# A change to a kernel

A Trainium2 kernel in raw Bass. Each change is traced through the code before it is run; then its result is given, and at the end why.

## The inputs

From the reference program:

~~~python
kernel_name = 'mk_conv_seq_d4_conv_nchw16_r4_045031'
~~~

The reference program's inputs, by name, type and shape:

~~~text
x: float32 [16, 16, 32, 32]
L0_conv_pn_g: float32 [1024]
L0_conv_pn_b: float32 [1024]
L0_conv_Wqk_p: float32 [1024, 2048]
L0_conv_Wv_p: float32 [1024, 1024]
L0_conv_conv_p_w: float32 [128, 1, 3, 3]
L0_conv_conv_p_b: float32 [128]
L0_conv_Wout_p: float32 [1024, 1024]
L0_conv_pln_g: float32 [1024]
L0_conv_pln_b: float32 [1024]
L0_conv_Wqk_w: float32 [1024, 2048]
L0_conv_wn_g: float32 [16384]
L0_conv_wn_b: float32 [16384]
L0_conv_Wv_w: float32 [16384, 1024]
L0_conv_conv_w_w: float32 [128, 1, 3, 3]
L0_conv_conv_w_b: float32 [128]
L0_conv_Wout_w: float32 [1024, 16384]
L1_conv_w1: float32 [16, 16, 3, 3]
L1_conv_b1: float32 [16]
L1_conv_w2: float32 [16, 16, 3, 3]
L1_conv_b2: float32 [16]
L2_conv_w1: float32 [16, 16, 3, 3]
L2_conv_b1: float32 [16]
L2_conv_w2: float32 [16, 16, 3, 3]
L2_conv_b2: float32 [16]
L3_conv_alpha_param: float32 []
L3_conv_beta_param: float32 []
~~~

## The kernel

This version passes the check below. Parts that the changes do not touch are left out, as marked.

~~~python
from contextlib import ExitStack
import concourse.bass as bass
from concourse import mybir
F32 = mybir.dt.float32
FR = mybir.dt.float32r
ALU = mybir.AluOpType
ACT = mybir.ActivationFunctionType
AX = mybir.AxisListType
P = 128
B, C, S = 16, 16, 32
HEADS = 8
PS = 8
PPW = S // PS
TOK = B * PPW * PPW
PD = PS * PS * C
WD = S * S * C
DH = PD // HEADS
KC = PD // P
TT = TOK // P
NBLK = TT * HEADS
BL = B // TT
G = 4
RG = S // G
WP = S + 2
ROWF = WP * B
ROW = S * B
NSLOT = 4
SLOTF = KC * 1024
PREFIX = ["q", "V0", "V1", "k", "V2", "V3", "V4", "v", "V5", "V6", "V7", "wq", "wk", "o"]
NV = WD // P // KC
NO = WD // 1024
V_FIRST = 8
STEPS = 10
NCH = 4
CC = C // NCH
HALF = ROW // 2
SLOTS = STEPS * NCH
LOOP_FROM = NCH + 3
LOOPS = (SLOTS + 1 - LOOP_FROM) // NCH
LOOP_END = LOOP_FROM + NCH * LOOPS
LN_EPS, D_EPS, DT = 1e-5, 1e-6, 0.01
LN2 = 0.6931471805599453
NCONV = 4
WB = 8
WAVES = S // WB
NPIECE = 4
QUAD = 32
def columns(w, layer):
    return (0 if w == 0 else WB * w - 1 - layer), (S if w == WAVES - 1 else WB * (w + 1) - 1 - layer)
def convs_after(s):
    if s == NO - 1:
        return [(WAVES - 1, layer) for layer in range(NCONV)]
    return [(w, s - G + 1 - G * w) for w in range(WAVES - 1) if 0 <= s - G + 1 - G * w < NCONV]
def halo_rows(eng, copy, shifts, w, layer, source, waits, halo_sem):
    a_, b_ = columns(w, layer)
    src, halo = source
    at = slice(a_ * B, b_ * B)
    cols = lambda part, g0, g1, dw: src[part, g0:g1, a_ + dw:b_ + dw, :].rearrange("p g w b -> p g (w b)")
    for semaphore, count in waits:
        eng.wait_ge(semaphore, count)
    for dw in shifts:
        copy(halo[dw * QUAD:(dw + 1) * QUAD, 1:G, at], cols(slice(P - QUAD, P), 0, G - 1, dw)).then_inc(halo_sem, 1)
    for n, dw in enumerate(shifts):
        eng.wait_ge(halo_sem, (w * NCONV + layer) * 2 * len(shifts) + n + 1)
        copy(halo[dw * QUAD:dw * QUAD + C, 0:G - 1, at], cols(slice(0, C), 1, G, dw)).then_inc(halo_sem, 1)
def pairs_done(w, layer, h):
    return (w * NCONV // 2 + layer // 2) * 2 + h + 1
PARAMS = [("pn_g", KC), ("pn_b", KC), ("pln_g", KC), ("pln_b", KC), ("wn_g", P), ("wn_b", P),
          ("cp_w", 9), ("cp_b", 1), ("cw_w", KC), ("cw_b", KC), ("conv_b", NCONV), ("alpha", 1), ("beta", 1),
          ("ident", P), ("mask", P), ("pool", P)]
COL, _at = {}, 0
for _n, _w in PARAMS:
    COL[_n] = (_at, _at + _w)
    _at += _w
NPARAM = _at
UX = ((1, "SV"), (-1, "-SV"))
UY = ((0, "2DV"), (1, "DV"), (-1, "DV"))
UXY = ((2, "DS"), (1, "2DS"), (-1, "-2DS"), (-2, "-DS"))
UYY = ((0, "6DD"), (1, "4DD"), (-1, "4DD"), (2, "DD"), (-2, "DD"))
UXX = ((0, "-2SS"), (2, "SS"), (-2, "SS"))
MATS = ["SV", "-SV", "DV", "2DV", "SS", "-2SS", "DS", "2DS", "-2DS", "-DS", "DD", "4DD", "6DD"]
NF = (S - 2) * B
EDGE_BANK = (3, 4, 0, 1)
NVM = 2 * len(MATS) * P
def build(nc, x_patch, x_window, x_conv, params, wqk_p, wv_p, wout_p, wqk_w, wv_w, wout_w,
          conv_band, conv_halo, vmats, edge, out):
    with ExitStack() as ctx:
        def sb(name, cols):
            return ctx.enter_context(nc.sbuf_tensor(name, [P, cols], F32))
        def sem(name):
            return ctx.enter_context(nc.semaphore(name))
        with ExitStack() as shared:
            vmr = shared.enter_context(nc.sbuf_tensor("vmr", [P, NVM], FR))
            u_parts = shared.enter_context(nc.sbuf_tensor("u_parts", [P, 2 * NCH * ROWF], FR))
        ring = sb("ring", NSLOT * SLOTF)
        prm = sb("prm", NPARAM)
# ... lines 97 to 100 left out
        reg_b = sb("reg_b", 2048)
# ... lines 102 to 107 left out
        bank = ctx.enter_context(nc.psum_tensor("bank", [P, 8, 512], F32))
        def par(name):
            a, b = COL[name]
            return prm[:, a:b]
# ... lines 112 to 128 left out
        at = [0]
        def sm(cols):
            at[0] += cols
            return small[:, at[0] - cols:at[0]]
        rstd_p, patch_part, patch_part2 = (reg_c[:, n * TOK:(n + 1) * TOK] for n in range(1, 4))
        wsum, wsq_sum, wrstd, pl_sum, pl_sq_sum, pl_rstd = (sm(B) for _ in range(6))
        pl = sm(KC * B)
        pl_sq = reg_f[:, 0:KC * B]
        pln = sm(KC * 2 * B)
        negmax, psum_exp, pinv = sm(NBLK), sm(NBLK), sm(NBLK)
        logit, lmax, wexp, wwt, omd, fct, line, ds, nds = (sm(2) for _ in range(9))
        eps_ln = sm(1)
        dst = sm(TOK // 4)
        wft = sm(KC * 2 * B)
        ld_patch, ld_prm, ld_win, ld_img = sem("ld_patch"), sem("ld_prm"), sem("ld_win"), sem("ld_img")
        ld_slot = [sem(f"ld_slot{r}") for r in range(NSLOT)]
        ld_band, ld_vm = sem("ld_band"), sem("ld_vm")
        pe = {n: sem("pe_" + n) for n in (
            "slot_used", "patch_mean", "patch_var", "win_mean", "pool", "win_var", "pl_mean", "pl_var", "qkv",
            "scores", "vt", "pt", "attn", "out", "ds", "conv", "fld1", "fld2", "edge", "chunk")}
        ve = {n: sem("ve_" + n) for n in (
            "order", "consts", "patch_part", "patch_centred", "fl", "win_sums", "win_centred", "win_sq_sums", "xw", "pl_sums",
            "pl_sq_sums", "pln", "negmax", "prob", "pf", "dsl", "stage", "conv", "bank_turn", "img",
            "clip1", "clip2", "num", "slope", "outer", "cross", "kh", "cliph", "diff", "clipd", "u", "pad", "fin", "halo", "u_in")}
        ac = {n: sem("ac_" + n) for n in (
            "order", "patch_sq", "patch_std", "fl", "win_sq", "win_std", "pl_std", "qkv", "vt", "exp", "pt", "rows",
            "wwk", "wv", "conv", "p2", "sqr", "lnw", "psq", "w15", "lnd", "inv", "beta", "x3", "hi", "halo", "u_in")}
        po = {n: sem("po_" + n) for n in ("zero", "stat", "bandz", "pick", "vm", "padz", "lo", "cxy", "m", "absum", "hn")}
        ld_last, st_out = [sem(f"ld_last{n}") for n in range(NPIECE)], sem("st_out")
        block = ctx.enter_context(nc.Block())
        stat = reg_e
        STATF = KC * B + B
        stat_v = [reg_e[:, 1024 + m * STATF:1024 + (m + 1) * STATF] for m in range(4)]
        CB = (RG + 2) * C
        bands = reg_c[:, 0:3 * NCONV * CB].rearrange("p (m n) -> p m n", n=CB)
        hmats = xw[:, 0:2 * NCONV * P].rearrange("p (m n) -> p m n", n=P)
        halo_of = {0: reg_e[:, :].rearrange("p (g n) -> p g n", g=G), 1: reg_f[:, :].rearrange("p (g n) -> p g n", g=G)}
        def halo_source(layer):
            return (xa4, halo_of[0]) if layer % 2 == 0 else (xb4, halo_of[1])
        def halo_waits(w, layer):
            if layer == 0:
                return [(ve["stage"], G * (w + 1)), (po["zero"], 4)]
            before = ve if layer % 2 == 0 else ac
            return [(before["conv"], pairs_done(w, layer - 1, 1))]
        la = [NVM + 2 * NCH * ROWF]
        def arena(cols):
            la[0] += cols
            return ring[:, la[0] - cols:la[0]]
        u = [reg_a[:, x * ROWF:(x + 1) * ROWF] for x in range(3)] + [reg_g[:, 0:ROWF]]
        u3 = lambda c: u[c].rearrange("p (w b) -> p w b", b=B)
        x3 = arena(NCH * ROW).rearrange("p (x n) -> p x n", x=NCH)
        edge_m = arena(P)
        dual = lambda cols: [arena(cols) for _ in range(2)]
        u_hi = [u_parts[:, c * ROWF:(c + 1) * ROWF] for c in range(NCH)]
        u_lo = [u_parts[:, (NCH + c) * ROWF:(NCH + c + 1) * ROWF] for c in range(NCH)]
        u_in = lambda c: u[c][:, B:(S + 1) * B]
        u_half = lambda c, half: u[c][:, B + half * HALF:B + (half + 1) * HALF]
        vm = ring[:, la[0]:la[0] + NVM]
        fld = dual(5 * NF)
        p2, cxy, mxy, slope = dual(NF), dual(NF), dual(NF), dual(NF)
        ab, abs_ = dual(2 * NF), dual(NF)
        num = dual(2 * NF)
        lnw, den = dual(NF), dual(2 * NF)
        kh = dual(2 * NF)
        hb, dif = ([reg_b[:, n * NF:(n + 1) * NF] for n in ns] for ns in ((0, 1), (2, 3)))
        assert la[0] <= NSLOT * SLOTF
        def bank_set(q):
            return 5 - 5 * q
        def fields_in(q, n, m=1):
            return bank[:, bank_set(q) + n:bank_set(q) + n + m, 0:NF]
        def mat(name, first):
            n = MATS.index(name) + (0 if first else len(MATS))
            return vmr[:, n * P:(n + 1) * P]
        def slot_ready(eng, k):
            eng.wait_ge(ld_slot[k % NSLOT], 16 * (k // NSLOT + 1))
        k0 = len(PREFIX)
        k1 = k0 + NV - V_FIRST
        U_PREFIX = V_FIRST + 2
        U_V = U_PREFIX + NV - V_FIRST
        U_ALL = U_V + NO
# ... lines 209 to 218 left out
        def _(sp):
            sp.dma_start(reg_a[:, :], x_patch).then_inc(ld_patch, 16)
            sp.dma_start(xw[:, 0:P * B], x_window).then_inc(ld_win, 16)
            vslot = 0
            for k, kind in enumerate(PREFIX + ["V"] * NSLOT):
                if k >= NSLOT:
                    sp.wait_ge(*released[k - NSLOT])
                if kind in ("q", "k"):
                    n0 = 0 if kind == "q" else PD
                    src = wqk_p.rearrange("(p k) n -> p k n", k=KC)[:, :, n0:n0 + PD]
                elif kind == "v":
                    src = wv_p.rearrange("(p k) n -> p k n", k=KC)
                elif kind == "o":
                    src = wout_p.rearrange("(h d) n -> d h n", d=DH)
                elif kind in ("wq", "wk"):
                    src = wqk_w[("wq", "wk").index(kind)].rearrange("p (k n) -> p k n", k=KC)
                else:
                    src = wv_w[vslot].rearrange("p (k n) -> p k n", k=KC)
                    vslot += 1
                sp.dma_start(slot[k % NSLOT], src).then_inc(ld_slot[k % NSLOT], 16)
            with sp.Fori(1, (NV - V_FIRST) // NSLOT) as i:
                for m in range(NSLOT):
                    sp.wait_ge(pe["slot_used"], i * NSLOT + (U_PREFIX + m - NSLOT + 1))
                    r = (k0 + m) % NSLOT
                    sp.dma_start(ring[:, r * SLOTF:(r + 1) * SLOTF], wv_w[i * NSLOT + (V_FIRST + m)]).then_inc(ld_slot[r], 16)
            with sp.Fori(0, NO // NSLOT - 1) as i:
                for m in range(NSLOT):
                    sp.wait_ge(pe["slot_used"], i * NSLOT + (U_V + m - NSLOT + 1))
                    r = (k1 + m) % NSLOT
                    sp.dma_start(ring[:, r * SLOTF:(r + 1) * SLOTF], wout_w[i * NSLOT + m]).then_inc(ld_slot[r], 16)
            for s_ in range(NO - NSLOT, NO):
                sp.wait_ge(pe["slot_used"], U_V + s_ - NSLOT + 1)
                r = (k1 + s_) % NSLOT
                if s_ < NO - 1:
                    sp.dma_start(ring[:, r * SLOTF:(r + 1) * SLOTF], wout_w[s_]).then_inc(ld_slot[r], 16)
            for n in range(NPIECE):
                sp.dma_start(ring[:, r * SLOTF + n * SLOTF // NPIECE:r * SLOTF + (n + 1) * SLOTF // NPIECE],
                             wout_w[NO - 1, :, n * SLOTF // NPIECE:(n + 1) * SLOTF // NPIECE]).then_inc(ld_last[n], 16)
            sp.wait_ge(pe["slot_used"], U_ALL)
            sp.dma_start(vm, vmats).then_inc(ld_vm, 16)
            sp.dma_start(edge_m, edge).then_inc(ld_vm, 16)
            for x in range(NCH):
                sp.wait_ge(ve["fin"], x + 1)
                sp.dma_start(out[x * P:(x + 1) * P, :], x3[:, x, :]).then_inc(st_out, 16)
            sp.wait_ge(st_out, 16 * NCH)
        @block.tensor
        def _(te):
            def used(ins):
                ins.then_inc(pe["slot_used"], 1)
            def all_sum(dst, src, ready, value, signal):
                te.wait_ge(ready, value)
                te.matmul(dst, ones[:, :], src, start=True, stop=True).then_inc(pe[signal], 1)
            def project_t(k, first, between=None):
                slot_ready(te, k)
                for h in range(HEADS):
# ... lines 274 to 286 left out
            def thin(k, lhs, b_, n0, start, stop, pieces=False):
                for c in range(KC):
                    if pieces and c % (KC // NPIECE) == 0:
                        te.wait_ge(ld_last[c // (KC // NPIECE)], 16)
                    for j in range(4):
                        ins = te.matmul(bank[32 * j:32 * j + 32, b_, n0:n0 + 256], lhs(c),
                                        slot[k % NSLOT][:, c, 256 * j:256 * j + 256],
                                        start=start and c == 0, stop=stop and c == KC - 1, skip_group_check=True)
                return ins
            def v_slot(s):
                k = PREFIX.index(f"V{s}")
                slot_ready(te, k)
                used(thin(k, lambda c: xw[:, (s * KC + c) * B:(s * KC + c) * B + 2 * B], 7, 0, s == 0, False))
# ... lines 300 to 306 left out
            def window_sums():
                te.wait_ge(ve["patch_centred"], 1)
                all_sum(bank[:, 0, 0:B], wsq_sum, ve["win_sq_sums"], 1, "win_var")
                all_sum(bank[:, 1, 0:B], pl_sum, ve["pl_sums"], 1, "pl_mean")
# ... lines 311 to 381 left out
            with te.Fori(0, (NV - V_FIRST) // NSLOT) as i:
                for m in range(NSLOT):
                    te.wait_ge(ld_slot[(k0 + m) % NSLOT], i * 16 + 16 * ((k0 + m) // NSLOT + 1))
                    te.wait_ge(po["stat"], i * NSLOT + (m + 1))
                    used(thin(k0 + m, lambda c: stat_v[m][:, c * B:(c + 2) * B], 7, 0, False, False))
            def conv(w, layer):
                a_, b_ = columns(w, layer)
                src, halo = halo_source(layer)
                out_ = lambda g: bank[:, g, 0:(b_ - a_) * B]
                for g in range(G):
                    if layer % 2:
                        te.wait_ge(ac["conv"], pairs_done(w, layer - 1, g // 2))
                    elif layer:
                        te.wait_ge(ve["conv"], pairs_done(w, layer - 1, g // 2))
                    elif w:
                        te.wait_ge(ve["conv"], pairs_done(w - 1, NCONV - 1, g // 2))
                    for dw in range(3):
                        te.matmul(out_(g), bands[:, layer * 3 + dw, C:C + P],
                                  src[:, g, a_ + dw:b_ + dw, :], start=(dw == 0), stop=False)
                te.wait_ge(ac["halo"], 2 * (w * NCONV + layer + 1))
                te.wait_ge(ve["halo"], 4 * (w * NCONV + layer + 1))
                for g in range(G):
                    te.matmul(out_(g), hmats[0:6 * C, layer + (NCONV if g == G - 1 else 0), :], halo[0:6 * C, g, a_ * B:b_ * B],
                              start=False, stop=True).then_inc(pe["conv"], 1)
            def chunk_rows(x, g, half):
                w0 = half * S // 2
                return te.matmul(bank[QUAD * g:QUAD * (g + 1), 4 + x, (1 - half) * HALF:(2 - half) * HALF],
                                 pick[:, x * QUAD:(x + 1) * QUAD],
                                 xa4[:, g, 1 + w0:1 + w0 + S // 2, :], start=True, stop=True, skip_group_check=True)
            for s_ in range(NO):
# ... lines 412 to 416 left out
                if s_ == NO - 1:
                    te.wait_ge(po["pick"], 1)
                    te.wait_ge(ve["conv"], pairs_done(WAVES - 2, NCONV - 1, 1))
                    for x in range(NCH):
                        te.wait_ge(ve["bank_turn"], NO + x + 1)
# ... lines 422 to 424 left out
                for w, layer in convs_after(s_):
# ... lines 426 to 429 left out
                    conv(w, layer)
            te.wait_ge(ac["u_in"], NCH)
            for h in range(2):
                te.wait_ge(ve["conv"], pairs_done(WAVES - 1, NCONV - 1, h))
                for x in range(NCH):
                    for g in (2 * h, 2 * h + 1):
                        ins = chunk_rows(x, g, 1)
                    if h:
                        ins.then_inc(pe["chunk"], 1)
            def stencil(dst, part, first, terms, high):
                p3 = part.rearrange("p (w b) -> p w b", b=B)
                for n, (off, m) in enumerate(terms):
                    last = te.matmul(dst[:, 0:NF], mat(m, first), p3[:, 2 + off:S + off, :],
                                     start=(high and n == 0), stop=(not high and n == len(terms) - 1))
                return last
            def fields(k, c, first, reuse):
                b1 = bank_set((c + 1) % 2)
                if first and c == 0:
                    te.wait_ge(ac["u_in"], NCH + 2)
                    te.wait_ge(ve["u_in"], 2)
                te.wait_ge(ac["hi"], k)
                if reuse:
                    te.wait_ge(ve["kh"], k - 2)
                for n, terms in enumerate((UX, UY, UXY)):
                    stencil(bank[:, b1 + n, :], u_hi[c], first, terms, True)
# ... lines 455 to 458 left out
                if reuse or c:
                    te.wait_ge(ve["clip2"], k - 1)
                for n, terms in enumerate((UYY, UXX)):
                    stencil(bank[:, 3 + n, :], u_hi[c], first, terms, True)
# ... lines 463 to 467 left out
                fields(c + 1, c, True, c >= 2)
            with te.Fori(1, STEPS) as i:
                for c in range(NCH):
                    fields(i * NCH + (c + 1), c, False, True)
            for x in range(NCH):
                if x < 2:
                    te.wait_ge(ve["clip2"], SLOTS)
                else:
                    te.wait_ge(ve["kh"], SLOTS - 1)
                te.wait_ge(ve["pad"], SLOTS - NCH + x + 1)
                te.matmul(bank[:, EDGE_BANK[x], :], edge_m, u_in(x), start=True, stop=True).then_inc(pe["edge"], 1)
        @block.vector
        def _(v):
            n_order = [0]
            def then(ins):
                n_order[0] += 1
                ins.then_inc(ve["order"], 1)
                v.wait_ge(ve["order"], n_order[0])
            def kb(row, k):
                return row.unsqueeze(1).to_broadcast([P, k, row.shape[1]])
# ... lines 488 to 498 left out
            then(v.tensor_scalar(mean, bank[:, 0, 0:TOK], 1.0 / PD, None, ALU.mult))
            v.tensor_tensor(fl, fl, kb(mean, KC), ALU.subtract).then_inc(ve["patch_centred"], 1)
            for w2 in range(2):
                ins = v.tensor_reduce(reg_g[:, w2 * 256:(w2 + 1) * 256],
# ... lines 503 to 518 left out
            v.wait_ge(pe["pool"], 1)
            v.tensor_tensor(xwk, xwk, kb(wsum, P), ALU.subtract).then_inc(ve["win_centred"], 1)
            for q in range(4):
                then(v.tensor_copy(pl[32 * q:32 * q + 32, :], bank[32 * q:32 * q + 32, 3, q * P:(q + 1) * P]))
# ... lines 523 to 536 left out
            then(v.tensor_tensor(xwk, xwk, par("wn_g").unsqueeze(2).to_broadcast([P, P, B]), ALU.mult))
            v.tensor_tensor(xwk, xwk, par("wn_b").unsqueeze(2).to_broadcast([P, P, B]), ALU.add).then_inc(ve["xw"], 1)
            v.wait_ge(ac["pl_std"], 1)
            then(v.reciprocal(pl_rstd, pl_rstd))
            then(v.tensor_tensor(pl3, pl3, kb(pl_rstd, KC), ALU.mult))
            then(v.tensor_tensor(pl3, pl3, par("pln_g").unsqueeze(2).to_broadcast([P, KC, B]), ALU.mult))
            v.tensor_tensor(pln.rearrange("p (k b) -> p k b", b=2 * B)[:, :, 0:B], pl3,
                            par("pln_b").unsqueeze(2).to_broadcast([P, KC, B]), ALU.add).then_inc(ve["pln"], 1)
            for n in range(4):
                v.wait_ge(pe["scores"], n + 1)
                if n == 0:
                    v.wait_ge(ac["qkv"], 12)
                then(v.scalar_tensor_tensor(prob[:, 4 * n:4 * n + 4, :],
                                            bank[:, n, :].rearrange("p (i k) -> p i k", k=P), DH ** -0.5,
                                            kb(par("mask"), 4), ALU.mult, ALU.add))
            v.tensor_reduce(negmax, prob, AX.X, ALU.max, negate=True).then_inc(ve["negmax"], 1)
            v.wait_ge(ac["vt"], 4)
            then(v.tensor_scalar(reg_g[:, :], reg_f[:, :], par("cp_w")[:, 4:5], par("cp_b"), ALU.mult, ALU.add))
# ... lines 555 to 588 left out
            v.wait_ge(pe["slot_used"], U_PREFIX)
            v.wait_ge(ac["wwk"], 1)
            qk = reg_b[:, 256:512]
            then(v.tensor_tensor(qk, bank[:, 6, 0:256], reg_b[:, 0:256], ALU.mult))
            then(v.tensor_reduce(logit, qk.rearrange("p (h d) -> p h d", h=2), AX.X, ALU.add))
            then(v.tensor_scalar(logit, logit, DH ** -0.5, None, ALU.mult))
            then(v.tensor_reduce(lmax, logit.unsqueeze(2), AX.X, ALU.max))
            v.tensor_tensor(logit, logit, lmax, ALU.subtract).then_inc(ve["dsl"], 1)
            v.wait_ge(ac["wwk"], 2)
            then(v.tensor_reduce(lmax, wexp.unsqueeze(2), AX.X, ALU.add))
            then(v.reciprocal(lmax, lmax))
# ... lines 600 to 609 left out
            then(v.tensor_scalar(reg_b[:, 0:64], ones[:, 0:64], ds[:, 0:1], None, ALU.mult))
            v.tensor_scalar(reg_b[:, 64:128], ones[:, 0:64], ds[:, 1:2], None, ALU.mult).then_inc(ve["dsl"], 1)
            v.wait_ge(pe["ds"], 1)
            for t in range(TT):
# ... lines 614 to 618 left out
            for t in range(TT):
# ... lines 620 to 623 left out
                v.tensor_tensor(xv, xv, tr.rearrange("p w (g b) -> p w g b", b=BL), ALU.add).then_inc(ve["img"], 1)
            v.wait_ge(ac["wv"], 1)
            wv_s, w0, t1, t2 = (reg_b[:, 256 * n:256 * n + 256] for n in range(4))
            for h in range(2):
# ... lines 628 to 635 left out
            v.tensor_tensor(wft, t1, t2, ALU.add).then_inc(ve["bank_turn"], NSLOT)
            def conv(w, layer):
                a_, b_ = columns(w, layer)
                for h in range(2):
                    v.wait_ge(pe["conv"], (w * NCONV + layer) * G + 2 * h + 2)
                    xv = xa4[:, 2 * h:2 * h + 2, 1 + a_:1 + b_, :]
                    v.scalar_tensor_tensor(
                        xv, bank[:, 2 * h:2 * h + 2, 0:(b_ - a_) * B].rearrange("p g (w b) -> p g w b", b=B),
                        par("conv_b")[:, layer:layer + 1], xv, ALU.add, ALU.add).then_inc(ve["conv"], 1)
            for s_ in range(NO):
                i, m = s_ // NSLOT, s_ % NSLOT
# ... lines 647 to 650 left out
                xv = xa4[:, m, 1 + WB * i:1 + WB * (i + 1), :]
                v.tensor_tensor(xv, xv, tr.rearrange("p (w b) -> p w b", b=2 * B)[:, :, 0:B],
                                ALU.add).then_inc(ve["stage"], 1)
                for w, layer in convs_after(s_):
                    halo_rows(v, v.tensor_copy, (1, 2), w, layer, halo_source(layer), halo_waits(w, layer), ve["halo"])
                    if layer % 2:
                        conv(w, layer)
            def f(par_, n, m=1):
                return fld[par_][:, n * NF:(n + m) * NF]
            def slot_step(k, q, c, new, old, end, first=False):
                n = 1 - q
                if old:
                    v.wait_ge(po["m"], k - 1)
                    v.tensor_tensor(num[n][:, 0:NF], mxy[n], fields_in(n, 2)[:, 0, :], ALU.subtract).then_inc(ve["num"], 1)
                if new:
                    v.wait_ge(pe["fld1"], k)
                    v.tensor_scalar(f(q, 0, 3).rearrange("p (x n) -> p x n", x=3), fields_in(q, 0, 3), 10.0, -10.0,
                                    ALU.min, ALU.max).then_inc(ve["clip1"], 1)
                if old:
                    v.wait_ge(ve["num"], k - 1)
                    v.wait_ge(po["hn"], k - 1)
                    v.wait_ge(ac["inv"], k - 1)
                    v.tensor_tensor(kh[n].rearrange("p (x n) -> p x n", x=2), num[n].rearrange("p (x n) -> p x n", x=2),
                                    fields_in(n, 0, 2), ALU.mult).then_inc(ve["kh"], 1)
                if new:
                    v.wait_ge(pe["fld2"], k)
                    v.tensor_scalar(f(q, 3, 2).rearrange("p (x n) -> p x n", x=2), bank[:, 3:5, 0:NF], 10.0, -10.0,
                                    ALU.min, ALU.max).then_inc(ve["clip2"], 1)
                    v.wait_ge(ac["sqr"], k)
                    v.scalar_tensor_tensor(slope[q], fields_in(q, 1)[:, 0, :], 1.0, p2[q],
                                           ALU.add, ALU.add).then_inc(ve["slope"], 1)
                    v.wait_ge(ve["clip2"], k)
                    v.scalar_tensor_tensor(ab[q].rearrange("p (x n) -> p x n", x=2), fields_in(q, 0, 2), 1.0,
                                           f(q, 3, 2).rearrange("p (x n) -> p x n", x=2),
                                           ALU.add, ALU.mult).then_inc(ve["outer"], 1)
                if end:
                    v.wait_ge(ac["beta"], k - 2)
                    v.scalar_tensor_tensor(dif[q], kh[q][:, 0:NF], par("alpha"), hb[q],
                                           ALU.mult, ALU.add).then_inc(ve["diff"], 1)
                if old:
                    v.wait_ge(ve["kh"], k - 1)
                    v.tensor_scalar(kh[n], kh[n], 5.0, -5.0, ALU.min, ALU.max).then_inc(ve["cliph"], 1)
                if end:
                    v.wait_ge(ve["diff"], k - 2)
                    v.tensor_scalar(dif[q], dif[q], 1.0, -1.0, ALU.min, ALU.max).then_inc(ve["clipd"], 1)
                if new:
                    v.wait_ge(po["cxy"], k)
                    v.scalar_tensor_tensor(cxy[q], cxy[q], -2.0, f(q, 2), ALU.mult, ALU.mult).then_inc(ve["cross"], 1)
                if end:
                    v.wait_ge(ve["clipd"], k - 2)
                    if first:
                        v.wait_ge(ac["x3"], k - 2)
                    inner = u[c][:, 2 * B:S * B]
                    v.scalar_tensor_tensor(inner, dif[q], DT, inner,
                                           ALU.mult, ALU.add).then_inc(ve["u"], 1)
                    v.wait_ge(ve["u"], k - 2)
                    v.tensor_copy(u3(c)[:, 1:S + 1:S - 1, :], u3(c)[:, 2:S:S - 3, :]).then_inc(ve["pad"], 1)
            for n in ("alpha", "beta"):
                then(v.scalar_tensor_tensor(par(n), par(n), -1.0, par(n), ALU.mult, ALU.max))
            for x in range(1, NCH, 2):
                v.wait_ge(pe["chunk"], NCH + x + 1)
                v.tensor_copy(u_half(x, 1), bank[:, 4 + x, 0:HALF]).then_inc(ve["u_in"], 1)
            finished = ((0,), (1,), (2, 3))
            for k in range(1, LOOP_FROM):
                slot_step(k, k % 2, (k - 3) % NCH, True, k > 1, k > 2, True)
            with v.Fori(1, LOOPS + 1) as i:
                for m in range(NCH):
                    slot_step(i * NCH + (m + 3), (m + 3) % 2, m, True, True, True)
            for k in range(LOOP_END, SLOTS + 3):
                slot_step(k, k % 2, (k - 3) % NCH, k <= SLOTS, k <= SLOTS + 1, True, False)
                for x in finished[k - SLOTS] if k >= SLOTS else ():
                    v.wait_ge(pe["edge"], x + 1)
                    v.wait_ge(ac["x3"], x + 1)
                    v.scalar_tensor_tensor(x3[:, x, :], bank[:, EDGE_BANK[x], :], 0.7, x3[:, x, :],
                                           ALU.mult, ALU.add).then_inc(ve["fin"], 1)
        @block.scalar
        def _(a):
            a.dma_start(prm[:, :], params).then_inc(ld_prm, 16)
            nc.scalar.preload_act_table_set("sqrt_and_others")
            a.wait_ge(ve["consts"], 1)
            a.wait_ge(ve["patch_centred"], 1)
            a.activation(reg_b[:, :], reg_a[:, :], ACT.Square).then_inc(ac["patch_sq"], 1)
            a.wait_ge(pe["patch_var"], 1)
            a.activation(rstd_p, bank[:, 1, 0:TOK], ACT.Sqrt, bias=eps_ln, scale=1.0 / PD).then_inc(ac["patch_std"], 1)
            a.wait_ge(ld_prm, 16)
            for c in range(KC):
                a.wait_ge(ve["fl"], c + 1)
                a.activation(fl[:, c, :], fl[:, c, :], ACT.Identity, bias=par("pn_b")[:, c:c + 1]).then_inc(ac["fl"], 1)
            a.wait_ge(ve["win_centred"], 1)
            a.activation(reg_g[:, :], xw[:, 0:P * B], ACT.Square).then_inc(ac["win_sq"], 1)
            for n in range(4):
                if n == 2:
                    a.wait_ge(pe["win_var"], 1)
                    a.activation(wrstd, bank[:, 0, 0:B], ACT.Sqrt, bias=eps_ln, scale=1.0 / WD).then_inc(ac["win_std"], 1)
                a.wait_ge(pe["qkv"], n + 1)
                a.activation(reg_c[:, n * 512:(n + 1) * 512], bank[:, 4 + n % 2, :], ACT.Copy).then_inc(ac["qkv"], 1)
            a.wait_ge(po["zero"], 1)
            a.dma_start(xa4[:, :, 1:S + 1, :], x_conv.rearrange("p (g w b) -> p g w b", g=G, b=B)).then_inc(ld_img, 16)
            for n in range(4):
                a.wait_ge(pe["qkv"], 4 + n + 1)
                a.activation(reg_d[:, n * 512:(n + 1) * 512], bank[:, 4 + n % 2, :], ACT.Copy).then_inc(ac["qkv"], 1)
            a.wait_ge(pe["pl_var"], 1)
            a.activation(pl_rstd, bank[:, 2, 0:B], ACT.Sqrt, bias=eps_ln, scale=1.0 / PD).then_inc(ac["pl_std"], 1)
            for n in range(4):
                a.wait_ge(pe["qkv"], 8 + n + 1)
                a.activation(reg_e[:, n * 512:(n + 1) * 512], bank[:, 4 + n % 2, :], ACT.Copy).then_inc(ac["qkv"], 1)
            for n in range(4):
                a.wait_ge(pe["vt"], n + 1)
                a.activation(reg_f[:, n * 512:(n + 1) * 512], bank[:, 4 + n % 2, :], ACT.Copy).then_inc(ac["vt"], 1)
            a.wait_ge(ve["negmax"], 1)
            for i in range(NBLK):
                a.activation(prob[:, i, :], prob[:, i, :], ACT.Exp, bias=negmax[:, i:i + 1],
                             accum_out=psum_exp[:, i:i + 1]).then_inc(ac["exp"], 1)
            for n in range(4):
                a.wait_ge(pe["pt"], n + 1)
                a.activation(reg_b[:, n * 512:(n + 1) * 512], bank[:, 4 + n % 2, :], ACT.Copy).then_inc(ac["pt"], 1)
            a.wait_ge(pe["slot_used"], U_PREFIX)
            a.activation(reg_b[:, 0:256], bank[:, 6, 256:512], ACT.Copy).then_inc(ac["wwk"], 1)
            a.wait_ge(ve["dsl"], 1)
            a.activation(wexp, logit, ACT.Exp).then_inc(ac["wwk"], 1)
            for n in range(4):
                a.wait_ge(pe["out"], n + 1)
                a.activation(reg_c[:, n * 512:(n + 1) * 512], bank[:, 4 + n % 2, :], ACT.Copy).then_inc(ac["rows"], 1)
            a.wait_ge(pe["slot_used"], U_V)
            a.wait_ge(ve["img"], TT)
            a.activation(reg_b[:, 0:256], bank[:, 7, 0:256], ACT.Copy).then_inc(ac["wv"], 1)
            nc.scalar.preload_act_table_set("natural_log_exp_and_others")
            for w, layer in [c for s_ in range(NO) for c in convs_after(s_)]:
                a_, b_ = columns(w, layer)
                halo_rows(a, lambda o, i: a.activation(o, i, ACT.Copy), (0,), w, layer, halo_source(layer),
                          halo_waits(w, layer), ac["halo"])
                if (w, layer) == (WAVES - 1, 0):
                    a.wait_ge(po["padz"], 2)
                    for x in range(NCH):
                        a.wait_ge(pe["chunk"], x + 1)
                        a.activation(u_half(x, 0), bank[:, 4 + x, HALF:2 * HALF], ACT.Copy).then_inc(ac["u_in"], 1)
                if layer % 2:
                    continue
                for h in range(2):
                    a.wait_ge(pe["conv"], (w * NCONV + layer) * G + 2 * h + 2)
                    a.activation(xb4[:, 2 * h:2 * h + 2, 1 + a_:1 + b_, :],
                                 bank[:, 2 * h:2 * h + 2, 0:(b_ - a_) * B].rearrange("p g (w b) -> p g w b", b=B),
                                 ACT.Relu, bias=par("conv_b")[:, layer:layer + 1]).then_inc(ac["conv"], 1)
            def u_there(c):
                a.wait_ge(ac["u_in"], NCH + c // 2 + 1)
                if c % 2:
                    a.wait_ge(ve["u_in"], c // 2 + 1)
            def high(k, c, later):
                if not later:
                    u_there(c)
                    a.activation(u_hi[c], u[c], ACT.Copy).then_inc(ac["hi"], 1)
                    return
                a.wait_ge(ve["pad"], k - NCH)
                a.wait_ge(pe["fld2"], k - NCH)
                a.activation(u_hi[c][:, B:(S + 1) * B], u_in(c), ACT.Copy).then_inc(ac["hi"], 1)
            def slot_step(k, q, new, end, c, first=False):
                if c is not None:
                    high(k + 1, c, not first or k >= NCH)
                if end:
                    a.wait_ge(ve["cliph"], k - 2)
                    a.activation(hb[q], kh[q][:, NF:2 * NF], ACT.Copy, scale=par("beta")).then_inc(ac["beta"], 1)
                if not new:
                    return
                a.wait_ge(ve["clip1"], k)
                a.activation(p2[q], fld[q][:, 0:NF], ACT.Square).then_inc(ac["p2"], 1)
                a.activation(fields_in(q, 0, 3), fld[q][:, 0:3 * NF].rearrange("p (x n) -> p x n", x=3),
                             ACT.Square).then_inc(ac["sqr"], 1)
                a.wait_ge(ve["slope"], k)
                a.activation(lnw[q], slope[q], ACT.Ln, bias=D_EPS).then_inc(ac["lnw"], 1)
                a.activation(den[q][:, 0:NF], slope[q], ACT.Square).then_inc(ac["psq"], 1)
                a.wait_ge(ac["lnw"], k)
                a.activation(den[q][:, NF:2 * NF], lnw[q], ACT.Exp, bias=LN2, scale=1.5).then_inc(ac["w15"], 1)
                a.wait_ge(ac["psq"], k)
                a.wait_ge(ac["w15"], k)
                a.activation(den[q], den[q], ACT.Ln, bias=D_EPS).then_inc(ac["lnd"], 1)
                a.wait_ge(ve["outer"], k)
                a.wait_ge(ac["lnd"], k)
                a.activation(fields_in(q, 0, 2), den[q].rearrange("p (x n) -> p x n", x=2), ACT.Exp,
                             scale=-1.0).then_inc(ac["inv"], 1)
                if first and k <= NCH:
                    a.activation(x3[:, k - 1, :], u_in(k - 1), ACT.Copy, scale=0.3).then_inc(ac["x3"], 1)
            for x in (0, 2):
                a.wait_ge(pe["chunk"], NCH + x + 1)
                a.activation(u_half(x, 1), bank[:, 4 + x, 0:HALF], ACT.Copy).then_inc(ac["u_in"], 1)
            high(1, 0, False)
            for k in range(1, LOOP_FROM):
                slot_step(k, k % 2, True, k > 2, k % NCH, True)
            with a.Fori(1, LOOPS + 1) as i:
                for m in range(NCH):
                    slot_step(i * NCH + (m + 3), (m + 3) % 2, True, True, (m + 3) % NCH)
            for k in range(LOOP_END, SLOTS + 3):
                slot_step(k, k % 2, k <= SLOTS, True, k % NCH if k < SLOTS else None)
        @block.gpsimd
        def _(p):
            p.memset(xa[:, :], 0.0).then_inc(po["zero"], 1)
            p.wait_ge(pe["scores"], 4)
            p.memset(reg_d[:, :], 0.0).then_inc(po["zero"], 1)
            p.wait_ge(pe["attn"], 4)
            p.wait_ge(ve["xw"], 1)
            for m in range(NSLOT):
                n = V_FIRST + m
                p.tensor_copy(stat_v[m], xw[:, n * KC * B:n * KC * B + STATF]).then_inc(po["stat"], 1)
# ... lines 853 to 877 left out
            p.memset(reg_a[:, :], 0.0).then_inc(po["padz"], 1)
            p.memset(reg_g[:, :], 0.0).then_inc(po["padz"], 1)
            p.wait_ge(ld_vm, 32)
            p.tensor_copy(vmr[:, :], vm).then_inc(po["vm"], 1)
            def low(k, c, later=True):
                p.wait_ge(ac["hi"], k)
                at = slice(B, (S + 1) * B) if later else slice(0, ROWF)
                p.tensor_tensor(u_lo[c][:, at], u[c][:, at], u_hi[c][:, at].bitcast(F32),
                                ALU.subtract).then_inc(po["lo"], 1)
            def slot_step(k, q, c, new, old, padded, later=True):
                n = 1 - q
                if old:
                    if padded:
                        p.wait_ge(ve["pad"], k - 3)
                    p.wait_ge(ve["cross"], k - 1)
                    p.tensor_tensor(abs_[n], ab[n][:, 0:NF], ab[n][:, NF:2 * NF], ALU.add).then_inc(po["absum"], 1)
                    p.wait_ge(po["absum"], k - 1)
                    p.tensor_tensor(num[n][:, NF:2 * NF], abs_[n], cxy[n], ALU.add).then_inc(po["hn"], 1)
                if c is not None:
                    low(k + 1, c, later)
                if new:
                    p.wait_ge(ve["clip1"], k)
                    p.tensor_tensor(cxy[q], fld[q][:, 0:NF], fld[q][:, NF:2 * NF], ALU.mult).then_inc(po["cxy"], 1)
                    p.wait_ge(ve["clip2"], k)
                    p.tensor_tensor(mxy[q], fld[q][:, 3 * NF:4 * NF], fld[q][:, 4 * NF:5 * NF], ALU.mult).then_inc(po["m"], 1)
            low(1, 0, False)
            for k in range(1, LOOP_FROM):
                slot_step(k, k % 2, k % NCH, True, k > 1, k > 3, k >= NCH)
            with p.Fori(1, LOOPS + 1) as i:
                for m in range(NCH):
                    slot_step(i * NCH + (m + 3), (m + 3) % 2, (m + 3) % NCH, True, True, True)
            for k in range(LOOP_END, SLOTS + 2):
                slot_step(k, k % 2, k % NCH if k < SLOTS else None, k <= SLOTS, True, True)
    return nc
def vertical_operators(np):
    sv = np.eye(S) * 2 + np.eye(S, k=1) + np.eye(S, k=-1)
    dv = np.eye(S, k=1) - np.eye(S, k=-1)
    edge = np.eye(S)
    edge[0], edge[S - 1] = edge[1], edge[S - 2]
    ops = {"SV": sv / 8, "DV": dv / 8, "SS": sv @ sv / 64, "DS": dv @ sv / 64, "DD": dv @ dv / 64}
    def op(name):
        factor = name[:-2]
        return {"": 1, "-": -1}.get(factor) or int(factor), ops[name[-2:]]
    four = lambda m: np.kron(m.T, np.eye(CC))
    mats = [four(op(n)[0] * op(n)[1]) for n in MATS] + [four(op(n)[0] * op(n)[1] @ edge) for n in MATS]
    return (np.concatenate(mats, 1).astype(np.float32), four(edge).astype(np.float32))
def kernel(**inputs):
# ... lines 925 to 948 left out
    cols = {
# ... lines 950 to 955 left out
        "conv_b": np.tile(conv_b.T, (RG, 1)),
# ... lines 957 to 966 left out
    for n in ("x_patch", "x_window", "x_conv", "params", "wqk_p", "wv_p", "wout_p", "wqk_w", "wv_w", "wout_w",
# ... lines 968 to 970 left out
        args.append(nc.dram_tensor(n, arrays[n].shape, F32, kind="ExternalInput").ap())
    args.append(nc.dram_tensor("out", (NCH * P, ROW), F32, kind="ExternalOutput").ap())
# ... lines 973 to 977 left out
~~~

## The check

Each version is built for the chip and then run in the instruction-level simulator with its race detector on. The run must end, and the outputs must be finite and agree with the reference within bounds. A version can fail by a data race, a semaphore race, a deadlock, NaN or inf, wrong values, a read of memory that it has not written, or a refusal by the build. The simulator fills memory that was never written with NaN and refuses most reads of bytes that still belong to an earlier tile.

## Change 1, to the kernel above

~~~diff
--- before.py
+++ after.py
@@ -139,6 +139,7 @@
         logit, lmax, wexp, wwt, omd, fct, line, ds, nds = (sm(2) for _ in range(9))
         eps_ln = sm(1)
         dst = sm(TOK // 4)
+        neg_ab, ten_ab, mid_ab = sm(2), sm(2), sm(1)
         wft = sm(KC * 2 * B)
         ld_patch, ld_prm, ld_win, ld_img = sem("ld_patch"), sem("ld_prm"), sem("ld_win"), sem("ld_img")
         ld_slot = [sem(f"ld_slot{r}") for r in range(NSLOT)]
@@ -149,10 +150,10 @@
         ve = {n: sem("ve_" + n) for n in (
             "order", "consts", "patch_part", "patch_centred", "fl", "win_sums", "win_centred", "win_sq_sums", "xw", "pl_sums",
             "pl_sq_sums", "pln", "negmax", "prob", "pf", "dsl", "stage", "conv", "bank_turn", "img",
-            "clip1", "clip2", "num", "slope", "outer", "cross", "kh", "cliph", "diff", "clipd", "u", "pad", "fin", "halo", "u_in")}
+            "clip1", "clip2", "num", "slope", "outer", "cross", "kh", "diff", "clipd", "u", "scales", "fin", "halo", "u_in")}
         ac = {n: sem("ac_" + n) for n in (
             "order", "patch_sq", "patch_std", "fl", "win_sq", "win_std", "pl_std", "qkv", "vt", "exp", "pt", "rows",
-            "wwk", "wv", "conv", "p2", "sqr", "lnw", "psq", "w15", "lnd", "inv", "beta", "x3", "hi", "halo", "u_in")}
+            "wwk", "wv", "conv", "p2", "sqr", "lnw", "psq", "w15", "lnd", "inv", "low_end", "ends", "x3", "pad", "hi", "halo", "u_in")}
         po = {n: sem("po_" + n) for n in ("zero", "stat", "bandz", "pick", "vm", "padz", "lo", "cxy", "m", "absum", "hn")}
         ld_last, st_out = [sem(f"ld_last{n}") for n in range(NPIECE)], sem("st_out")
         block = ctx.enter_context(nc.Block())
@@ -190,7 +191,8 @@
         num = dual(2 * NF)
         lnw, den = dual(NF), dual(2 * NF)
         kh = dual(2 * NF)
-        hb, dif = ([reg_b[:, n * NF:(n + 1) * NF] for n in ns] for ns in ((0, 1), (2, 3)))
+        up, ends = dual(2 * NF), dual(2 * NF)
+        dif = reg_b[:, 0:NF]
         assert la[0] <= NSLOT * SLOTF
         def bank_set(q):
             return 5 - 5 * q
@@ -474,7 +476,7 @@
                     te.wait_ge(ve["clip2"], SLOTS)
                 else:
                     te.wait_ge(ve["kh"], SLOTS - 1)
-                te.wait_ge(ve["pad"], SLOTS - NCH + x + 1)
+                te.wait_ge(ac["pad"], SLOTS - NCH + x + 1)
                 te.matmul(bank[:, EDGE_BANK[x], :], edge_m, u_in(x), start=True, stop=True).then_inc(pe["edge"], 1)
         @block.vector
         def _(v):
@@ -657,11 +659,8 @@
                         conv(w, layer)
             def f(par_, n, m=1):
                 return fld[par_][:, n * NF:(n + m) * NF]
-            def slot_step(k, q, c, new, old, end, first=False):
+            def slot_step(k, q, c, new, old, first=False):
                 n = 1 - q
-                if old:
-                    v.wait_ge(po["m"], k - 1)
-                    v.tensor_tensor(num[n][:, 0:NF], mxy[n], fields_in(n, 2)[:, 0, :], ALU.subtract).then_inc(ve["num"], 1)
                 if new:
                     v.wait_ge(pe["fld1"], k)
                     v.tensor_scalar(f(q, 0, 3).rearrange("p (x n) -> p x n", x=3), fields_in(q, 0, 3), 10.0, -10.0,
@@ -683,41 +682,44 @@
                     v.scalar_tensor_tensor(ab[q].rearrange("p (x n) -> p x n", x=2), fields_in(q, 0, 2), 1.0,
                                            f(q, 3, 2).rearrange("p (x n) -> p x n", x=2),
                                            ALU.add, ALU.mult).then_inc(ve["outer"], 1)
-                if end:
-                    v.wait_ge(ac["beta"], k - 2)
-                    v.scalar_tensor_tensor(dif[q], kh[q][:, 0:NF], par("alpha"), hb[q],
-                                           ALU.mult, ALU.add).then_inc(ve["diff"], 1)
                 if old:
-                    v.wait_ge(ve["kh"], k - 1)
-                    v.tensor_scalar(kh[n], kh[n], 5.0, -5.0, ALU.min, ALU.max).then_inc(ve["cliph"], 1)
-                if end:
-                    v.wait_ge(ve["diff"], k - 2)
-                    v.tensor_scalar(dif[q], dif[q], 1.0, -1.0, ALU.min, ALU.max).then_inc(ve["clipd"], 1)
+                    v.wait_ge(ac["ends"], k - 1)
+                    v.scalar_tensor_tensor(dif, ends[n][:, 0:NF], mid_ab, ends[n][:, NF:2 * NF],
+                                           ALU.subtract, ALU.add).then_inc(ve["diff"], 1)
                 if new:
                     v.wait_ge(po["cxy"], k)
                     v.scalar_tensor_tensor(cxy[q], cxy[q], -2.0, f(q, 2), ALU.mult, ALU.mult).then_inc(ve["cross"], 1)
-                if end:
-                    v.wait_ge(ve["clipd"], k - 2)
+                if old:
+                    v.wait_ge(ve["diff"], k - 1)
+                    v.tensor_scalar(dif, dif, 1.0, -1.0, ALU.min, ALU.max).then_inc(ve["clipd"], 1)
+                    v.wait_ge(ve["clipd"], k - 1)
                     if first:
-                        v.wait_ge(ac["x3"], k - 2)
+                        v.wait_ge(ac["x3"], k - 1)
                     inner = u[c][:, 2 * B:S * B]
-                    v.scalar_tensor_tensor(inner, dif[q], DT, inner,
+                    v.scalar_tensor_tensor(inner, dif, -DT, inner,
                                            ALU.mult, ALU.add).then_inc(ve["u"], 1)
-                    v.wait_ge(ve["u"], k - 2)
-                    v.tensor_copy(u3(c)[:, 1:S + 1:S - 1, :], u3(c)[:, 2:S:S - 3, :]).then_inc(ve["pad"], 1)
+                if new:
+                    v.wait_ge(po["m"], k)
+                    v.tensor_tensor(num[q][:, 0:NF], mxy[q], fields_in(q, 2)[:, 0, :], ALU.subtract).then_inc(ve["num"], 1)
             for n in ("alpha", "beta"):
                 then(v.scalar_tensor_tensor(par(n), par(n), -1.0, par(n), ALU.mult, ALU.max))
+            both = prm[:, COL["alpha"][0]:COL["beta"][1]]
+            then(v.tensor_scalar(neg_ab, both, -1.0, None, ALU.mult))
+            then(v.tensor_scalar(ten_ab, both, 10.0, None, ALU.mult))
+            then(v.tensor_tensor(mid_ab, par("alpha"), par("beta"), ALU.add))
+            v.tensor_scalar(mid_ab, mid_ab, 5.0, None, ALU.mult).then_inc(ve["scales"], 1)
             for x in range(1, NCH, 2):
                 v.wait_ge(pe["chunk"], NCH + x + 1)
                 v.tensor_copy(u_half(x, 1), bank[:, 4 + x, 0:HALF]).then_inc(ve["u_in"], 1)
-            finished = ((0,), (1,), (2, 3))
+            v.wait_ge(ve["scales"], 1)
+            finished = ((0, 1), (2, 3))
             for k in range(1, LOOP_FROM):
-                slot_step(k, k % 2, (k - 3) % NCH, True, k > 1, k > 2, True)
+                slot_step(k, k % 2, (k - 2) % NCH, True, k > 1, True)
             with v.Fori(1, LOOPS + 1) as i:
                 for m in range(NCH):
-                    slot_step(i * NCH + (m + 3), (m + 3) % 2, m, True, True, True)
-            for k in range(LOOP_END, SLOTS + 3):
-                slot_step(k, k % 2, (k - 3) % NCH, k <= SLOTS, k <= SLOTS + 1, True, False)
+                    slot_step(i * NCH + (m + 3), (m + 3) % 2, (m + 1) % NCH, True, True)
+            for k in range(LOOP_END, SLOTS + 2):
+                slot_step(k, k % 2, (k - 2) % NCH, k <= SLOTS, True)
                 for x in finished[k - SLOTS] if k >= SLOTS else ():
                     v.wait_ge(pe["edge"], x + 1)
                     v.wait_ge(ac["x3"], x + 1)
@@ -795,26 +797,36 @@
                 a.wait_ge(ac["u_in"], NCH + c // 2 + 1)
                 if c % 2:
                     a.wait_ge(ve["u_in"], c // 2 + 1)
+            def pad(k, c):
+                a.wait_ge(ve["u"], k)
+                a.activation(u3(c)[:, 1:S + 1:S - 1, :], u3(c)[:, 2:S:S - 3, :], ACT.Copy).then_inc(ac["pad"], 1)
             def high(k, c, later):
                 if not later:
                     u_there(c)
                     a.activation(u_hi[c], u[c], ACT.Copy).then_inc(ac["hi"], 1)
                     return
-                a.wait_ge(ve["pad"], k - NCH)
+                pad(k - NCH, c)
+                a.wait_ge(ac["pad"], k - NCH)
                 a.wait_ge(pe["fld2"], k - NCH)
                 a.activation(u_hi[c][:, B:(S + 1) * B], u_in(c), ACT.Copy).then_inc(ac["hi"], 1)
-            def slot_step(k, q, new, end, c, first=False):
+            def slot_step(k, q, new, old, c, first=False):
+                n = 1 - q
                 if c is not None:
                     high(k + 1, c, not first or k >= NCH)
-                if end:
-                    a.wait_ge(ve["cliph"], k - 2)
-                    a.activation(hb[q], kh[q][:, NF:2 * NF], ACT.Copy, scale=par("beta")).then_inc(ac["beta"], 1)
+                if new:
+                    a.wait_ge(ve["clip1"], k)
+                    a.activation(p2[q], fld[q][:, 0:NF], ACT.Square).then_inc(ac["p2"], 1)
+                    a.activation(fields_in(q, 0, 3), fld[q][:, 0:3 * NF].rearrange("p (x n) -> p x n", x=3),
+                                 ACT.Square).then_inc(ac["sqr"], 1)
+                if old:
+                    a.wait_ge(ve["kh"], k - 1)
+                    a.activation(up[n], kh[n], ACT.Relu, bias=5.0).then_inc(ac["low_end"], 1)
+                    a.wait_ge(ac["low_end"], k - 1)
+                    a.activation(ends[n][:, 0:NF], up[n][:, 0:NF], ACT.Relu, bias=ten_ab[:, 0:1], scale=neg_ab[:, 0:1])
+                    a.activation(ends[n][:, NF:2 * NF], up[n][:, NF:2 * NF], ACT.Relu, bias=ten_ab[:, 1:2],
+                                 scale=neg_ab[:, 1:2]).then_inc(ac["ends"], 1)
                 if not new:
                     return
-                a.wait_ge(ve["clip1"], k)
-                a.activation(p2[q], fld[q][:, 0:NF], ACT.Square).then_inc(ac["p2"], 1)
-                a.activation(fields_in(q, 0, 3), fld[q][:, 0:3 * NF].rearrange("p (x n) -> p x n", x=3),
-                             ACT.Square).then_inc(ac["sqr"], 1)
                 a.wait_ge(ve["slope"], k)
                 a.activation(lnw[q], slope[q], ACT.Ln, bias=D_EPS).then_inc(ac["lnw"], 1)
                 a.activation(den[q][:, 0:NF], slope[q], ACT.Square).then_inc(ac["psq"], 1)
@@ -833,13 +845,18 @@
                 a.wait_ge(pe["chunk"], NCH + x + 1)
                 a.activation(u_half(x, 1), bank[:, 4 + x, 0:HALF], ACT.Copy).then_inc(ac["u_in"], 1)
             high(1, 0, False)
+            a.wait_ge(ve["scales"], 1)
             for k in range(1, LOOP_FROM):
-                slot_step(k, k % 2, True, k > 2, k % NCH, True)
+                slot_step(k, k % 2, True, k > 1, k % NCH, True)
             with a.Fori(1, LOOPS + 1) as i:
                 for m in range(NCH):
                     slot_step(i * NCH + (m + 3), (m + 3) % 2, True, True, (m + 3) % NCH)
-            for k in range(LOOP_END, SLOTS + 3):
+            for k in range(LOOP_END, SLOTS + 2):
                 slot_step(k, k % 2, k <= SLOTS, True, k % NCH if k < SLOTS else None)
+                if k > SLOTS - 2:
+                    pad(k - 1, (k - 2) % NCH)
+                if k == SLOTS - 2:
+                    pad(SLOTS - 3, 0)
         @block.gpsimd
         def _(p):
             p.memset(xa[:, :], 0.0).then_inc(po["zero"], 1)
@@ -884,11 +901,11 @@
                 at = slice(B, (S + 1) * B) if later else slice(0, ROWF)
                 p.tensor_tensor(u_lo[c][:, at], u[c][:, at], u_hi[c][:, at].bitcast(F32),
                                 ALU.subtract).then_inc(po["lo"], 1)
-            def slot_step(k, q, c, new, old, padded, later=True):
+            def slot_step(k, q, c, new, old, after, later=True):
                 n = 1 - q
                 if old:
-                    if padded:
-                        p.wait_ge(ve["pad"], k - 3)
+                    if after:
+                        p.wait_ge(ve["u"], k - 2)
                     p.wait_ge(ve["cross"], k - 1)
                     p.tensor_tensor(abs_[n], ab[n][:, 0:NF], ab[n][:, NF:2 * NF], ALU.add).then_inc(po["absum"], 1)
                     p.wait_ge(po["absum"], k - 1)
@@ -902,7 +919,7 @@
                     p.tensor_tensor(mxy[q], fld[q][:, 3 * NF:4 * NF], fld[q][:, 4 * NF:5 * NF], ALU.mult).then_inc(po["m"], 1)
             low(1, 0, False)
             for k in range(1, LOOP_FROM):
-                slot_step(k, k % 2, k % NCH, True, k > 1, k > 3, k >= NCH)
+                slot_step(k, k % 2, k % NCH, True, k > 1, k > 2, k >= NCH)
             with p.Fori(1, LOOPS + 1) as i:
                 for m in range(NCH):
                     slot_step(i * NCH + (m + 3), (m + 3) % 2, (m + 3) % NCH, True, True, True)
~~~

### Trace

1. Hunks in order.
- `neg_ab, ten_ab, mid_ab = sm(2), sm(2), sm(1)`: five new columns of `small`, before `wft`.
- Semaphores: ve loses "cliph" and "pad" and gains "scales"; ac loses "beta" and gains "low_end", "ends", "pad".
- `up`, `ends` join the ring arena; `hb` goes, and `dif` becomes one buffer, `reg_b[:, 0:NF]`.
- PE edge matmuls wait on `ac["pad"]`.
- Vector `slot_step`: num moves to the end of slot k; the update of u moves from two slots later to one; the pad copy leaves; scale constants are added; the tail shortens.
- ACT: `pad`, the Relu pair, reordered squares, new tail pads.
- GpSimd: waits `ve["u"], k - 2` instead of pad k - 3.

2. Constants: KC = 8, SLOTF = 8192, NF = 480, SLOTS = 40, LOOP_FROM = 7, LOOPS = 34 // 4 = 8, LOOP_END = 39. Straight slots are 1..6, the Fori covers 7..38, and the tail runs 39..41.

3. Arena space. It starts at 3328 + 4352 = 7680 columns; x3 gives 9728 and edge_m 9856. Then fld gives 14656; p2, cxy, mxy and slope 18496; ab 20416; abs_ 21376; num 23296; lnw and den 26176; kh 28096; up and ends 31936. The limit is 32768, so the assert holds. The size of `small` is on a line left out; named uses total 867 and become 872, and no finding rests on this.

4. Is the arithmetic the same? `up` = max(kh + 5, 0); `ends` = max(10a - a*up, 0) = a*(5 - clip(kh)), with a already made nonnegative. Subtracting 5(alpha + beta) from the sum of both gives minus the old sum. The update uses `-DT`, so the sign is restored. Alpha and beta are adjacent in PARAMS, so `both` is two columns. The values agree.

5. Who writes the new operands? `neg_ab`, `ten_ab` and `mid_ab` are written on Vector with `then` between them, and the last increments "scales"; both Vector and ACT wait for it before slot 1. ACT takes `[P,1]` scale and bias; the Trainium skill's ScalarE page allows immediates or per-partition pointers for these, so `bias=5.0` is legal as an operand there. How the builder supplies that float is not printed.

6. Can the single `dif` be overwritten while still read? In slot k, diff (k - 1) follows `v.wait_ge(po["hn"], k - 1)`. GpSimd emits hn (k - 1) after `p.wait_ge(ve["u"], k - 2)` for k > 2. So the previous u instruction has finished reading. The in-place clip waits for diff and the update waits for clipd. Closed.

7. The `ends` pair: the first activation carries no increment and the second carries "ends". The skill calls ScalarE's queue strict FIFO, and the increment sits on the later engine instruction. Reuse of `ends[n]` two slots later follows `ve["kh"]`, which comes after the Vector clip that waited for the earlier diff. No fault appears here.

8. Moved num: in slot k it waits po m k, after `ac["sqr"], k` was already waited, so mxy and the squared field are ready. kh in slot k + 1 waits num k. PE reuse of that bank set waits kh, which follows num. Closed.

9. First trips on Vector, the x3 wait. The call is `slot_step(k, k % 2, (k - 2) % NCH, True, k > 1, True)` for k = 1..6, with first=True. In the update stands `v.wait_ge(ac["x3"], k - 1)`. At k = 2, 3, 4, 5 it asks for 1, 2, 3, 4. At k = 6 it asks for 5. What produces x3? Only `if first and k <= NCH:` on ACT, with `.then_inc(ac["x3"], 1)`, at k = 1..4. The total is 4. Before the change the wait was k - 2 and reached 4 at k = 6, which matched; LOOP_FROM is unchanged. So Vector stops in slot 6, ahead of the fifth update, with no later increment possible.

10. Does anything release it? ACT, PE and GpSimd do not increment x3 elsewhere in the printed code, and x3 increments sit in ACT program order well before this. Vector never issues u 5; GpSimd slot 7 then waits u 5, and ACT eventually waits `ve["slope"], 7`. All queues stop.

11. The remaining place is the tail of pads. `high` performs pad(k - 4): its last call is high(40, 3) in slot 39, giving pad 36. The tail adds pad(38, 1), pad(39, 2), pad(40, 3) at k = 39, 40, 41. `if k == SLOTS - 2: pad(SLOTS - 3, 0)` needs k = 38, but the tail begins at 39 and the Fori ends at 38. Pad 37 is never issued. The count ends at 39, while PE for x = 3 waits `ac["pad"]` at 40. That is a second hang, independent of the first.

12. Middle trip, k = 15 (i = 3, m = 0): Vector uses c = 1 = (15 - 2) % 4; ACT does pad(12, 3), whose u 12 belongs to chunk (12 - 1) % 4 = 3. The indices agree, so the loop body itself is consistent.

13. Weighing: the arithmetic, the arena and the buffer orders hold. The wait for x3 at 5 against a supply of 4 is met on every schedule in slot 6, before the missing pad can matter. A refusal by the build over `small` or a float bias is the lesser possibility. The forecast is that the run stops in a deadlock.

Verdict before the run: it deadlocks (chance of passing: 2 in 100).

### Result

The version deadlocked.

~~~text
DeadlockException: Deadlock detected!
simulate(): machine quiescent with 44 timeline(s) still parked — deadlock:
  core 0 I-163: parked on SemWait { wait: SyncWait { sync_type: semaphore, id: 161, ant_name: Some("ve_fin"), wait_mode: sem_ge_imm, wait_value: Some(1), wait_reg: None }, receive_overhead_ns: 0 }
  core 0 I-2204: parked on SemWait { wait: SyncWait { sync_type: semaphore, id: 156, ant_name: Some("ve_kh"), wait_mode: sem_ge_reg, wait_value: None, wait_reg: Some("PE_tmp_2120") }, receive_overhead_ns: 29 }
~~~

## Trying a fix

Step 9 holds: Vector wants x3 at 5 of 4 in slot 6. The PE's register wait on `ve_kh`, value unprinted, fits 6 in fields 8; SP's `ve_fin` 1 lies downstream. Step 11's unissued pad 37 also needs repair: bound the x3 wait and issue that pad in slot 39.

~~~diff
--- before.py
+++ after.py
@@ -694,5 +694,5 @@
                     v.tensor_scalar(dif, dif, 1.0, -1.0, ALU.min, ALU.max).then_inc(ve["clipd"], 1)
                     v.wait_ge(ve["clipd"], k - 1)
-                    if first:
+                    if first and k <= NCH + 1:
                         v.wait_ge(ac["x3"], k - 1)
                     inner = u[c][:, 2 * B:S * B]
@@ -854,8 +854,7 @@
             for k in range(LOOP_END, SLOTS + 2):
                 slot_step(k, k % 2, k <= SLOTS, True, k % NCH if k < SLOTS else None)
-                if k > SLOTS - 2:
-                    pad(k - 1, (k - 2) % NCH)
-                if k == SLOTS - 2:
+                if k == LOOP_END:
                     pad(SLOTS - 3, 0)
+                pad(k - 1, (k - 2) % NCH)
         @block.gpsimd
         def _(p):
~~~

The x3 waits now ask for 1 to 4, one per first update of a chunk. Slot 39 issues pads 36, 37 and 38 in order, then slots 40 and 41 add 39 and 40, matching the PE's edge waits. Each pad's `ve["u"]` count is reachable before the edge results are needed. A race in the tail or in the single `dif`, or values outside the bounds, remains possible, but the printed chains order these buffers. Chance of passing: 87 in 100.

The patched version passed the check.

The run confirms that the version with both hunks ends with values in bounds and no reported race; it was not run on a chip. No run tested either hunk alone, so that the missing pad alone would hang rests on the code. The patch cures both faults and gives up nothing: updates 1 to 4 still wait for their x3 copies, and update 5 needs no new one. The printed lines show no other place to mend.

## Why change 1 failed

The rule comes from the code: a wait may ask for no more than the increments that can ever arrive. It decides the x3 wait in slot 6 and, for the second fault, the edge wait for x = 3. Before the change, Vector made the pad copy with every update, so no tail condition could miss one. A chip would hang as well, since the Trainium skill on debugging hangs lists unsatisfiable semaphore waits as a cause.

The trace in hindsight. The forecast of a deadlock was right, and step 9 decided it. Step 11's pad fault is real by the code: `high` issues 36 pads and the failing tail three.

Step 10 is false in "ACT eventually waits `ve["slope"], 7`". In slot 7 ACT passes the waits of `high` and parks at `a.wait_ge(ve["clip1"], k)` at 7, which Vector, parked in slot 6, never issues, so the slope wait is not reached.

The doubts over `small` (left-out line) and the float bias are settled for the simulator: the program built and ran.

To carry over. When a step moves to another slot or engine, recount the last value of each wait on it or in it against the increments that the producer's guards allow, and check that each tail condition names a slot the tail loop visits.
